# A change to a kernel

A Trainium2 kernel in raw Bass. Each change is traced through the code before it is run; then its result is given, and at the end why.

## The inputs

From the reference program:

~~~python
kernel_name = 'mk_macaron_d1_jaxref_r8_867f2d'
_drawn_inputs = setup_inputs
def setup_inputs(seed: int=0):
    np.random.seed(seed)
    _w = jnp.asarray
    def _L0_attn_setup():
        import jax, jax.numpy as jnp
        import numpy as np
        B, L, D = (2, 256, 128)
        H, HD = (16, 64)
        LD = 32
        key = jax.random.key(seed)
        ks = jax.random.split(key, 6)
        s = lambda fan_in: 1.0 / np.sqrt(fan_in)
        x_bld = jax.random.normal(ks[0], (B, L, D), dtype=jnp.float32)
        Wq = jax.random.normal(ks[1], (D, H, HD), dtype=jnp.float32) * s(D)
        Wkv_down = jax.random.normal(ks[2], (D, LD), dtype=jnp.float32) * s(D)
        Wk_up = jax.random.normal(ks[3], (LD, H, HD), dtype=jnp.float32) * s(LD)
        Wv_up = jax.random.normal(ks[4], (LD, H, HD), dtype=jnp.float32) * s(LD)
        Wout = jax.random.normal(ks[5], (H, HD, D), dtype=jnp.float32) * s(H * HD)
        return {'x_bld': x_bld, 'Wq': Wq, 'Wkv_down': Wkv_down, 'Wk_up': Wk_up, 'Wv_up': Wv_up, 'Wout': Wout}
    _L0_attn_in = _L0_attn_setup()
    def _L0_ffn_setup():
        import jax, jax.numpy as jnp
        import numpy as np
        INT4_QMAX = 7.0
        def simulate_quantize_int4(w):
            scale = jnp.max(jnp.abs(w)) / INT4_QMAX
            q = jnp.clip(jnp.round(w / scale), -8.0, 7.0)
            return q * scale
        key = jax.random.key(seed)
        k_x, k_w, k_bias, k_a, k_b = jax.random.split(key, 5)
        d_in, features, rank = (128, 128, 16)
        x = jax.random.normal(k_x, (4, 1024, d_in), dtype=jnp.float32)
        kernel = jax.random.normal(k_w, (d_in, features), dtype=jnp.float32)
        bias = jax.random.normal(k_bias, (features,), dtype=jnp.float32)
        a = jax.random.normal(k_a, (d_in, rank), dtype=jnp.float32) * (1.0 / np.sqrt(d_in))
        b = jax.random.normal(k_b, (rank, features), dtype=jnp.float32) * 0.01
        return {'x': x, 'kernel': kernel, 'bias': bias, 'a': a, 'b': b}
    _L0_ffn_in = _L0_ffn_setup()
    _d = {'L0_attn_x_bld': _L0_attn_in['x_bld'], 'L0_attn_Wq': _L0_attn_in['Wq'], 'L0_attn_Wkv_down': _L0_attn_in['Wkv_down'], 'L0_attn_Wk_up': _L0_attn_in['Wk_up'], 'L0_attn_Wv_up': _L0_attn_in['Wv_up'], 'L0_attn_Wout': _L0_attn_in['Wout'], 'L0_ffn_kernel': _L0_ffn_in['kernel'], 'L0_ffn_bias': _L0_ffn_in['bias'], 'L0_ffn_a': _L0_ffn_in['a'], 'L0_ffn_b': _L0_ffn_in['b']}
    _x0 = _d['L0_attn_x_bld']
    _d['L0_attn_x_bld'] = jax.random.normal(jax.random.fold_in(jax.random.key(seed), 1), (16, 512, 128), dtype=_x0.dtype)
    del _x0
    return _d
def setup_inputs(seed=0):
    import zlib
    import numpy as np
    out = dict(_drawn_inputs(seed))
    spreads = {}
    factors = {'L0_ffn_a': 8.0, 'L0_ffn_b': 8.0}
    for name, (base, spread) in spreads.items():
        noise = np.random.default_rng([zlib.crc32(name.encode()), seed]).standard_normal(out[name].shape)
        drawn = base * np.exp(spread * noise) if base else spread * noise
        out[name] = jnp.asarray(drawn.astype(out[name].dtype))
    for name, factor in factors.items():
        out[name] = (out[name] * factor).astype(out[name].dtype)
    return out
~~~

## The kernel

This version passes the check below. Parts that the changes do not touch are left out, as marked.

~~~python
from contextlib import ExitStack
import concourse.bass as bass
from concourse import mybir
F32 = mybir.dt.float32
F32R = mybir.dt.float32r
ALU = mybir.AluOpType
ACT = mybir.ActivationFunctionType
AX = mybir.AxisListType
P = 128
B, L, D = 16, 512, 128
H, HD, LD = 16, 64, 32
RANK = 16
TT = L // P
HG = P // LD
G = H // HG
EPS = 1e-5
QMAX = 7.0
MASKED = -3.0e38
ROUND = 1.5 * 2.0 ** 23
KS = 3 * LD
KM = KS + 1
F_UNITS = 9
HALF = H // 2
RING = 3
MAX_TILES = HALF * TT
A_DELAY = 6
A_ORDER = ([(0, i) for i in range(MAX_TILES)] + [(1, i) for i in range(A_DELAY)] + [(0, None)]
           + [(1, i) for i in range(A_DELAY, MAX_TILES)] + [(1, None)])
A_UNITS = len(A_ORDER)
A_TURNS = A_UNITS // RING
MAX_T = [A_ORDER.index((half, None)) for half in range(2)]
T_UNITS = 3
STEPS = G * TT
SCORES = STEPS * HG
DMA = 16
Q_DMAS = 3 * HG
def wait_batch(eng, sem, t, off, per, k):
    if isinstance(t, int):
        if t * per + off * per + k > 0:
            eng.wait_ge(sem, t * per + off * per + k)
    else:
        eng.wait_ge(sem, t * per + (off * per + k))
def nth(par):
    return DMA // 2, DMA - DMA // 2 * par
A_SHARE = [0, 2, 5, 2, 2, 2, 6, 8, 4, 5, 5, 6, 5, 4, 5, 4]
assert sum(A_SHARE) == A_UNITS - 1 and len(A_SHARE) == STEPS
def units_of(s):
    first = sum(A_SHARE[:s])
    return list(range(first, first + A_SHARE[s]))
FRONT_AT = [1, 2, 5, 6, 8, 9, 11, 13, 14]
TAIL_AT = [7, 10, 12]
LAG = 2
BUFS = 4
def macaron_block(nc, x, wq, wkv_down, wk_up, wv_up, wout, ffn_w, ffn_bias, ffn_a, ffn_b, out):
    ctx = ExitStack()
    with ctx:
        def sb(name, shape, dt=F32):
            return ctx.enter_context(nc.sbuf_tensor(name, shape, dt))
        def sem(name):
            return ctx.enter_context(nc.semaphore(name))
        x_tiles = x.rearrange("b (i p) d -> b p i d", p=P)
# ... lines 62 to 64 left out
        wv_in = sb("wv_in", [LD, H * HD])
        wout_in = sb("wout_in", [P, H // 2, D])
        wkv3 = sb("wkv3", [P, 3, LD])
        ffn_in = sb("ffn_in", [P, D])
        a_in = sb("a_in", [P, RANK])
        b_in = sb("b_in", [RANK, D])
        half_bias = sb("half_bias", [P, D])
        identity = sb("identity", [P, P])
        ones = sb("ones", [P, P])
# ... lines 74 to 76 left out
        wq_t = sb("wq_t", [P, H // 2, D])
        wk_t = sb("wk_t", [P, H // 2, LD])
        wv_t = sb("wv_t", [P, H // 2, LD])
        a_t = sb("a_t", [RANK, P])
        w_query = sb("w_query", [P, H // 2, 2, LD])
        w_out = sb("w_out", [P, G, D])
        w_ffn = sb("w_ffn", [P, D])
        absmax = sb("absmax", [P, 4])
        quant = sb("quant", [P, 2, D])
        x_in = sb("x_in", [P, 2, TT, D])
# ... lines 87 to 92 left out
        f_stats = sb("f_stats", [P, 2, TT, 6])
        f_mv = sb("f_mv", [P, 2, TT, 2])
        f_var = sb("f_var", [P, 2, TT])
        f_rstd = sb("f_rstd", [P, 2, TT])
# ... lines 97 to 102 left out
        xn = sb("xn", [P, TT, D])
        xn_t = sb("xn_t", [P, L])
        xn3 = sb("xn3", [P, TT, D])
        xn3_t = sb("xn3_t", [P, L])
        q_high = sb("q_high", [P, G, L], F32R)
        q_low = sb("q_low", [P, G, L], F32R)
        lat_staged = sb("lat_staged", [P, TT, LD])
        keys_staged = sb("keys_staged", [KS, L], F32R)
# ... lines 111 to 120 left out
        banks = [ctx.enter_context(nc.psum_tensor(f"bank{i}", [P, L], F32)) for i in range(8)]
        ring, (aux, score0, score1, y_bank, den_bank) = banks[:RING], banks[RING:]
        scores = [score0, score1]
        w_loaded = sem("w_loaded")
        const_made = sem("const_made")
        w_pe = sem("w_pe")
        w_dve = sem("w_dve")
        w_chain = sem("w_chain")
        x_loaded = [sem("x_loaded0"), sem("x_loaded1")]
        xb_made = sem("xb_made")
        f_dve = sem("f_dve")
        f_moments = sem("f_moments")
        f_pool = sem("f_pool")
        f_rstd_made = sem("f_rstd_made")
        f_normed = sem("f_normed")
        f_full = sem("f_full")
        f_free = sem("f_free")
        qh_made = sem("qh_made")
        kh_made = sem("kh_made")
# ... lines 140 to 166 left out
        def wait_batch_alone(eng, sem, t, off, per, k):
            wait_batch(eng, sem, t, off, per, k)
            eng.sem_inc(waits_passed, 1)
        def stages(t):
            known = isinstance(t, int)
            return [not known or 0 <= t + off < B for off in (0, 1, 2, -1)]
        LOOP_FROM, LOOP_TO = 2, B - 4
        def rounds(eng, one_round):
            for t in range(-2, LOOP_FROM):
                one_round(t, t % 2)
            with eng.Fori(LOOP_FROM, LOOP_TO, 2) as t:
                one_round(t, 0)
                one_round(t + 1, 1)
            for t in range(LOOP_TO, B + 1):
                one_round(t, t % 2)
        block = ctx.enter_context(nc.Block())
        @block.sync
        def _(sp):
            for dst, src in (
                (wq_in[:], wq.rearrange("d h k -> d (h k)")),
                (wk_in[:], wk_up.rearrange("c h k -> c (h k)")),
                (wv_in[:], wv_up.rearrange("c h k -> c (h k)")),
                (wout_in[:], wout.rearrange("(g e) k o -> (e k) g o", e=2)),
                (ffn_in[:], ffn_w), (a_in[:], ffn_a), (b_in[:], ffn_b),
                (wkv3[:, 0, :], wkv_down), (wkv3[:, 1, :], wkv_down), (wkv3[:, 2, :], wkv_down),
                (half_bias[:], ffn_bias.rearrange("(o f) -> o f", o=1).broadcast_to([P, D])),
            ):
                sp.dma_start(dst, src).then_inc(w_loaded, DMA)
            sp.dma_start(x_in[:, 0], x_tiles[0]).then_inc(x_loaded[0], DMA)
            def one_round(t, par):
                attend, top, prep, end = stages(t)
                def place_max(half):
                    wait_batch_alone(sp, a_free[MAX_T[half] % RING], t, 1 - half, A_TURNS, MAX_T[half] // RING + 1)
                    dst = q_stack[(1 + half + par) % 2][KS:KM, half * HALF:(half + 1) * HALF, :]
                    sp.dma_start(dst.rearrange("o h (i q) -> o (h i) q", q=P).bitcast(F32),
                                 max_t[half][:].bitcast(F32)).then_inc(max_landed[half], DMA)
                if attend:
                    place_max(1)
                if top:
                    wait_batch_alone(sp, f_free, t, 1, F_UNITS, 9)
                    wait_batch_alone(sp, pv_done, t, -1, STEPS, STEPS)
                    sp.dma_start(lat[1 - par][:], lat_staged[:]).then_inc(lat_landed, DMA)
                if end:
                    wait_batch_alone(sp, x1_saved[1 - par], t, -1, *nth(1 - par))
                    wait_batch_alone(sp, t_free, t, -2, T_UNITS, 1)
                    sp.dma_start(x1_back[:], out_tiles[t - 1]).then_inc(x1_loaded, DMA)
                if not isinstance(t, int) or t + 3 < B:
                    wait_batch_alone(sp, f_normed, t, 1, 2, 1)
                    wait_batch_alone(sp, xb_made, t, 1, 1, 1)
                    sp.dma_start(x_in[:, 1 - par], x_tiles[t + 3]).then_inc(x_loaded[1 - par], DMA)
                if prep:
                    wait_batch_alone(sp, f_free, t, 2, F_UNITS, 2)
                    sp.dma_start(out_tiles[t + 2], x1[:, par]).then_inc(x1_saved[par], DMA)
                def stack_queries(half):
                    wait_batch_alone(sp, f_free, t, 2, F_UNITS, 3 + 2 * (half + 1))
                    wait_batch_alone(sp, s_full, t, 0, SCORES, SCORES // 2 * (half + 1))
                    g0 = 2 * half
                    for e in range(HG):
                        for part, src in enumerate((q_high, q_high, q_low)):
                            dst = q_stack[par][part * LD:(part + 1) * LD, g0 * HG:(g0 + 2) * HG, :]
                            dst = dst.rearrange("c (g e) l -> c g e l", e=HG)[:, :, e, :]
                            sp.dma_start(dst.bitcast(F32), src[e * LD:(e + 1) * LD, g0:g0 + 2, :].bitcast(F32)).then_inc(q_stacked[half], DMA)
                if prep:
                    stack_queries(0)
                if top:
                    place_max(0)
                if end:
                    wait_batch_alone(sp, t_free, t, -1, T_UNITS, 3)
                    sp.dma_start(out_tiles[t - 1], x3[:]).then_inc(out_stored, DMA)
                if prep:
                    wait_batch_alone(sp, f_free, t, 2, F_UNITS, 8)
                    wait_batch_alone(sp, s_full, t, 0, SCORES, SCORES)
                    sp.dma_start(keys[par][0:KS, :].bitcast(F32), keys_staged[:].bitcast(F32)).then_inc(keys_landed, DMA)
                    stack_queries(1)
# ... lines 241 to 260 left out
            def one_round(t, par):
                attend, top, prep, end = stages(t)
                def scale_and_bias(moments, per, off, mv, var, rstd, shift, chain, links, done):
                    wait_batch_alone(pool, moments, t, off, per, per)
                    nc.gpsimd.tensor_scalar(var, mv[:, :, 1], EPS, None, ALU.add).then_inc(chain, 1)
                    nc.gpsimd.tensor_scalar(shift[:, 0], mv[:, :, 0], -1.0, None, ALU.mult).then_inc(chain, 1)
                    wait_batch(pool, chain, t, off, links, links - 1)
                    nc.gpsimd.tensor_tensor(rstd, var, neg_half[:], ALU.pow).then_inc(chain, 1)
                    wait_batch(pool, chain, t, off, links, links)
                    nc.gpsimd.tensor_tensor(shift[:, 1], shift[:, 0], rstd, ALU.mult).then_inc(done, 1)
                def scale_y(g):
                    wait_batch(pool, den_made, t, -1, TT + G, TT + 1 + g)
                    if g == 0:
                        wait_batch(pool, y_free, t, -1, G, G)
                    nc.gpsimd.tensor_tensor(y_norm[:, g, :], y_sb[:, g, :], y_norm[:, g, :], ALU.mult).then_inc(y_normed, 1)
                for s in range(STEPS):
                    if prep and s == 0:
                        wait_batch_alone(pool, f_moments, t, 2, 2, 1)
                        nc.gpsimd.tensor_scalar(f_var[:, 0], f_mv[:, 0, :, 1], EPS, None, ALU.add).then_inc(f_pool, 1)
                        wait_batch(pool, f_pool, t, 2, 4, 1)
                        nc.gpsimd.tensor_tensor(f_rstd[:, 0], f_var[:, 0], neg_half[:], ALU.pow).then_inc(f_rstd_made, 1)
                        wait_batch(pool, f_free, t, 1, F_UNITS, 2)
                        nc.gpsimd.tensor_tensor(xb[:], x_in[:, par], half_bias[:, None, :].broadcast_to([P, TT, D]),
                                                ALU.add).then_inc(xb_made, 1)
                    if prep and s == FRONT_AT[1] + 2:
                        wait_batch(pool, f_normed, t, 1, 2, 2)
                        scale_and_bias(f_moments, 2, 2, f_mv[:, 1], f_var[:, 1], f_rstd[:, 1], f_shift,
                                       f_pool, 4, f_rstd_made)
                    if end and s == LAG + 3:
                        scale_y(0)
                        scale_y(1)
                    if end and s == LAG + 4:
                        scale_y(2)
                        scale_y(3)
                    if end and s == TAIL_AT[0] + 2:
                        wait_batch(pool, t_normed, t, -2, 1, 1)
                        scale_and_bias(t_moments, 1, -1, t_mv, t_var[:], t_rstd[:], t_shift, t_pool, 3, t_rstd_made)
                    if attend:
                        n = min(P, L)
                        wait_batch_alone(pool, exp_done, t, 0, SCORES, HG * (s + 1))
                        diag = probs[s % BUFS][:, :, 0:n]
                        nc.gpsimd.affine_select(out=diag, in_=diag, compare_op=ALU.is_ge, fill=0.0, base=0,
                                                pattern=[[0, HG], [1, n]], channel_multiplier=-1).then_inc(p_ready, 1)
                    if end and s == TAIL_AT[1]:
                        wait_batch(pool, t_free, t, -1, T_UNITS, 1)
                        nc.gpsimd.tensor_tensor(x2b[:], x2[:], half_bias[:, None, :].broadcast_to([P, TT, D]),
                                                ALU.add).then_inc(x2b_made, 1)
            rounds(pool, one_round)
        @block.scalar
        def _(act):
            def one_round(t, par):
                attend, top, prep, end = stages(t)
                def read_max(half):
                    v = MAX_T[half]
                    wait_batch(act, a_full, t, 1 - half, A_UNITS, v + 1)
                    wait_batch(act, max_landed[half], t, 1 - half, DMA, 0)
                    nc.scalar.activation(max_t[half][:], ring[v % RING][0:MAX_TILES, 0:P], ACT.Copy,
                                         scale=-1.0).then_inc(a_free[v % RING], 1)
                def exp(s, e):
                    n = L - P * (s % TT)
                    u = HG * s + e
                    wait_batch(act, s_full, t, 0, SCORES, u + 1)
                    if e == 0:
                        wait_batch(act, pv_done, t, 0, STEPS, s - BUFS + 1)
                    nc.scalar.activation(probs[s % BUFS][:, e, 0:n], scores[u % 2][:, 0:n], ACT.Exp).then_inc(exp_done, 1)
                def read_y(off, g):
                    wait_batch(act, y_full, t, off, G, g + 1)
                    wait_batch(act, y_normed, t, off - 1, G, g + 1)
                    nc.scalar.activation(y_sb[:, g, :], y_bank[:], ACT.Copy).then_inc(y_free, 1)
                def normalise(dst, src, rstd, shift, tiles):
                    for i in tiles:
                        last = nc.scalar.activation(dst[:, i, :], src[:, i, :], ACT.Identity, bias=shift[:, 1, i:i + 1],
                                                    scale=rstd[:, i:i + 1])
                    return last
                for s in range(STEPS):
# ... lines 336 to 353 left out
                    if end and s - 1 == TAIL_AT[1]:
                        wait_batch(act, t_full, t, -1, T_UNITS, 2)
                        nc.scalar.activation(xn3_t[:], aux[:], ACT.Copy).then_inc(t_free, 1)
                    if prep and s - 1 in FRONT_AT:
                        u = FRONT_AT.index(s - 1)
                        wait_batch(act, f_full, t, 2, F_UNITS, u + 1)
                        if u in (0, 2):
                            nc.scalar.activation(xn_t[:], aux[:], ACT.Copy).then_inc(f_free, 1)
                        elif 3 <= u < 3 + G:
                            wait_batch(act, q_stacked[(u - 3) // 2], t, 2, Q_DMAS * DMA, 0)
                            nc.scalar.activation(q_high[:, u - 3, :], aux[:], ACT.Copy).then_inc(qh_made, 1)
                        elif u == 3 + G:
                            wait_batch(act, keys_landed, t, 2, DMA, 0)
                            nc.scalar.activation(keys_staged[:], aux[0:KS, :], ACT.Copy).then_inc(kh_made, 1)
                        elif u == 4 + G:
                            wait_batch(act, lat_landed, t, 2, DMA, 0)
                            nc.scalar.activation(lat_staged[:].rearrange("p i c -> p (i c)"), aux[:, 0:TT * LD],
                                                 ACT.Copy).then_inc(f_free, 1)
                    if prep and s == FRONT_AT[2]:
                        normalise(xn, x1[:, par], f_rstd[:, 1], f_shift, range(TT // 2, TT)).then_inc(f_normed, 1)
                    if end and s == TAIL_AT[1]:
                        normalise(xn3, x2, t_rstd, t_shift, range(TT // 2, TT)).then_inc(t_normed, 1)
# ... lines 376 to 383 left out
            rounds(act, one_round)
        @block.tensor
        def _(pe):
            pe.wait_ge(w_loaded, 11 * DMA)
            pe.wait_ge(const_made, 9 + G)
            for j in range(H // 2):
                nc.tensor.transpose(ring[j // 4][:, (j % 4) * P:(j % 4 + 1) * P], wq_in[:, j * P:(j + 1) * P], identity[:])
                nc.tensor.transpose(ring[2][:, j * LD:(j + 1) * LD], wk_in[:, j * P:(j + 1) * P], identity[0:LD, 0:LD])
                nc.tensor.transpose(aux[:, j * LD:(j + 1) * LD], wv_in[:, j * P:(j + 1) * P], identity[0:LD, 0:LD])
            nc.tensor.transpose(score0[0:RANK, 0:P], a_in[:], identity[:]).then_inc(w_pe, 1)
            pe.wait_ge(w_dve, 2)
            nc.tensor.transpose(score1[0:1, 0:P], absmax[:, 0:1], identity[:]).then_inc(w_pe, 1)
            nc.tensor.matmul(score0[:, 0:D], a_t[:], b_in[:], start=True, stop=True)
            for odd, (q_bank, o_bank) in enumerate(((ring[2], y_bank), (aux, den_bank))):
                rows = slice(odd * HD, (odd + 1) * HD)
                for j in range(H // 2):
                    e, g = (2 * j + odd) % HG, (2 * j + odd) // HG
                    nc.tensor.matmul(q_bank[:, j * LD:(j + 1) * LD], wq_t[rows, j, :], wk_t[rows, j, :],
                                     start=True, stop=True)
                    last = nc.tensor.matmul(o_bank[e * LD:(e + 1) * LD, g * D:(g + 1) * D], wv_t[rows, j, :],
                                            wout_in[rows, j, :], start=True, stop=True)
            last.then_inc(w_pe, 1)
            pe.wait_ge(w_dve, 3)
            nc.tensor.matmul(score1[:, 0:1], ones[0:1, :], absmax[0:1, 2:3], start=True, stop=True).then_inc(w_pe, 1)
            pe.wait_ge(w_dve, 4)
            def one_round(t, par):
                attend, top, prep, end = stages(t)
                def score(s, e):
                    g, j = divmod(s, TT)
                    u = HG * s + e
                    if e == 0 and j == 0 and g % 2 == 0:
                        wait_batch(pe, max_landed[g // 2], t, 0, DMA, DMA)
                    wait_batch(pe, exp_done, t, 0, SCORES, u - 1)
                    nc.tensor.matmul(scores[u % 2][:, 0:L - P * j], keys[par][:, j * P:(j + 1) * P],
                                     q_stack[par][:, g * HG + e, j * P:L], start=True, stop=True).then_inc(s_full, 1)
                def weigh_latents(off, s):
                    g, j = divmod(s, TT)
                    wait_batch(pe, p_ready, t, off, STEPS, s + 1)
                    if s == 0:
                        wait_batch(pe, lat_landed, t, off, DMA, DMA)
                    if j == 0:
                        wait_batch(pe, y_free, t, off, G, g)
                    for e in range(HG):
                        last = nc.tensor.matmul(y_bank[e * LD:(e + 1) * LD, j * P:L], lat[(par + off) % 2][:, j, :],
                                         probs[s % BUFS][:, e, 0:L - P * j], start=(j == 0), stop=(j == TT - 1))
                    if j == TT - 1:
                        last.then_inc(y_full, 1)
                def weigh_ones(off, s):
                    g, j = divmod(s, TT)
                    if s == 0:
                        wait_batch(pe, den_free, t, off, 1, 0)
                    for e in range(HG):
                        last = nc.tensor.matmul(den_bank[e * LD:(e + 1) * LD, j * P:L], group_ones[:, g, :],
                                                probs[s % BUFS][:, e, 0:L - P * j], start=(s == 0), stop=(s == STEPS - 1))
                    last.then_inc(pv_done, 1)
                def max_unit(v):
                    half, i = A_ORDER[v]
                    off, bank = 1, ring[v % RING]
                    if v == MAX_T[1]:
                        off = 0
                    wait_batch(pe, a_free[v % RING], t, off, A_TURNS, v // RING)
                    if i is None:
                        for w in (v - 1, v - 2) if half else ():
                            wait_batch(pe, a_free[w % RING], t, off, A_TURNS, w // RING + 1)
                        nc.tensor.transpose(bank[0:MAX_TILES, 0:P], maxima[:, half * MAX_TILES:(half + 1) * MAX_TILES],
                                            identity[:]).then_inc(a_full, 1)
                        return
                    if i == 0:
                        wait_batch(pe, q_stacked[half], t, 1, Q_DMAS * DMA, Q_DMAS * DMA)
                        if half == 0:
                            wait_batch(pe, keys_landed, t, 1, DMA, DMA)
                    h, j = half * HALF + i // TT, i % TT
                    nc.tensor.matmul(bank[:, 0:P * (j + 1)], q_stack[1 - par][0:KS, h, j * P:(j + 1) * P],
                                     keys[1 - par][0:KS, 0:P * (j + 1)], start=True, stop=True).then_inc(a_full, 1)
                def front_unit(u):
                    wait_batch(pe, f_free, t, 2, F_UNITS, u)
                    turns = sum(s <= FRONT_AT[u] for s in TAIL_AT)
                    if end:
                        wait_batch(pe, t_free, t, -1, T_UNITS, turns)
                    if u in (0, 2):
                        wait_batch(pe, f_normed, t, 2, 2, 1 + u // 2)
                        for i in range(TT):
                            last = nc.tensor.transpose(aux[:, i * P:(i + 1) * P], xn[:, i, :], identity[:])
                    elif u == 1:
                        for i in range(TT):
                            last = nc.tensor.matmul(aux[:, i * D:(i + 1) * D], xn_t[:, i * P:(i + 1) * P], w_ffn[:],
                                                    start=True, stop=True)
                    elif u < 7:
                        w = w_query[:, 2 * (u - 3):2 * (u - 2)].rearrange("p j e c -> p (j e c)")
                        last = nc.tensor.matmul(aux[:], w, xn_t[:], start=True, stop=True)
                    elif u == 7:
                        last = nc.tensor.matmul(aux[0:KS, :], wkv3[:].rearrange("p r c -> p (r c)"), xn_t[:],
                                                start=True, stop=True)
                    else:
                        for i in range(TT):
                            last = nc.tensor.matmul(aux[:, i * LD:(i + 1) * LD], xn_t[:, i * P:(i + 1) * P],
                                                    wkv3[:, 0, :], start=True, stop=True)
                    last.then_inc(f_full, 1)
                def tail_waits(u):
                    wait_batch(pe, t_free, t, -1, T_UNITS, u)
                    if prep:
                        turns = sum(s < TAIL_AT[u] for s in FRONT_AT)
                        wait_batch(pe, f_free, t, 2, F_UNITS, turns)
                    elif u == 0:
                        pe.wait_ge(f_free, F_UNITS * B)
                def project_out(i):
                    if i == 0:
                        tail_waits(0)
                        wait_batch(pe, y_normed, t, -1, G, G)
                    for g in range(G):
                        last = nc.tensor.matmul(aux[:, i * D:(i + 1) * D], y_norm[:, g, i * P:(i + 1) * P],
                                                w_out[:, g, :], start=(g == 0), stop=(g == G - 1))
                    if i == TT - 1:
                        last.then_inc(t_full, 1)
                def tail_unit(u):
                    tail_waits(u)
                    if u == 1:
                        wait_batch(pe, t_normed, t, -1, 1, 1)
                        for i in range(TT):
                            last = nc.tensor.transpose(aux[:, i * P:(i + 1) * P], xn3[:, i, :], identity[:])
                    else:
                        for i in range(TT):
                            last = nc.tensor.matmul(aux[:, i * D:(i + 1) * D], xn3_t[:, i * P:(i + 1) * P], w_ffn[:],
                                                    start=True, stop=True)
                    last.then_inc(t_full, 1)
# ... lines 509 to 511 left out
                    def max_units(slot):
                        for n, v in enumerate(tiles):
                            if n * slots // len(tiles) == slot:
                                max_unit(v)
# ... lines 516 to 548 left out
        def _(dve):
            nc.vector.memset(keys[0][KS:KM, :].bitcast(F32), 1.0).then_inc(const_made, 1)
            nc.vector.memset(keys[1][KS:KM, :].bitcast(F32), 1.0).then_inc(const_made, 1)
            dve.wait_ge(w_loaded, 11 * DMA)
            nc.vector.tensor_scalar(half_bias[:], half_bias[:], 0.5, None, ALU.mult).then_inc(w_dve, 1)
            nc.vector.tensor_reduce(absmax[:, 0:1], ffn_in[:], AX.X, ALU.max, apply_absolute_value=True)
            dve.wait_ge(w_pe, 1)
            for i in range(2):
                nc.vector.tensor_copy(wq_t[:, i * 4:(i + 1) * 4, :].rearrange("p j d -> p (j d)"), ring[i][:])
            nc.vector.tensor_copy(wk_t[:].rearrange("p j c -> p (j c)"), ring[2][:, 0:H // 2 * LD])
            nc.vector.tensor_copy(wv_t[:].rearrange("p j c -> p (j c)"), aux[:, 0:H // 2 * LD])
            nc.vector.tensor_copy(a_t[:], score0[0:RANK, 0:P]).then_inc(w_dve, 1)
            dve.wait_ge(w_pe, 2)
            chain = [0]
            def link(ins):
                chain[0] += 1
                ins.then_inc(w_chain, 1)
                dve.wait_ge(w_chain, chain[0])
            link(nc.vector.tensor_reduce(absmax[0:1, 1:2], score1[0:1, 0:P], AX.X, ALU.max))
            nc.vector.tensor_scalar(absmax[0:1, 2:3], absmax[0:1, 1:2], 1.0 / QMAX, None, ALU.mult).then_inc(w_dve, 1)
            dve.wait_ge(w_pe, 3)
            for odd, (q_bank, o_bank) in enumerate(((ring[2], y_bank), (aux, den_bank))):
                nc.vector.tensor_scalar(w_query[:, :, odd, :], q_bank[:, 0:H // 2 * LD].rearrange("p (j c) -> p j c", c=LD),
                                        HD ** -0.5, None, ALU.mult)
                for e in (odd, odd + 2):
                    rows = slice(e * LD, (e + 1) * LD)
                    nc.vector.tensor_copy(w_out[rows].rearrange("p g o -> p (g o)"), o_bank[rows, :])
            dve.wait_ge(w_pe, 4)
            link(nc.vector.tensor_copy(absmax[:, 3:4], score1[:, 0:1]))
            link(nc.vector.reciprocal(absmax[:, 1:2], absmax[:, 3:4]))
            link(nc.vector.tensor_scalar(quant[:, 0], ffn_in[:], absmax[:, 1:2], ROUND, ALU.mult, ALU.add))
            link(nc.vector.tensor_scalar(quant[:, 1], quant[:, 0], -ROUND, QMAX, ALU.add, ALU.min))
            link(nc.vector.tensor_scalar(quant[:, 0], quant[:, 1], -QMAX - 1.0, absmax[:, 3:4], ALU.max, ALU.mult))
            link(nc.vector.tensor_tensor(quant[:, 1], score0[:, 0:D], quant[:, 0], ALU.add))
            nc.vector.tensor_scalar(w_ffn[:], quant[:, 1], 0.5, None, ALU.mult).then_inc(w_dve, 1)
            def one_round(t, par):
                attend, top, prep, end = stages(t)
                def statistics(src, stats, chain):
                    for i in range(TT):
                        last = nc.vector.bn_stats(stats[:, i, :], src[:, i, :])
                    last.then_inc(chain, 1)
                def moments(stats, mv, chain, per, k, off, done):
                    wait_batch_alone(dve, chain, t, off, per, k)
                    for i in range(TT):
                        last = nc.vector.bn_aggr(mv[:, i, :], stats[:, i, :])
                    last.then_inc(done, 1)
                def max_unit(v):
                    half, i = A_ORDER[v]
                    if i is None:
                        return
                    h, j = half * HALF + i // TT, i % TT
                    n = P * (j + 1)
                    wait_batch_alone(dve, a_full, t, 1, A_UNITS, v + 1)
                    bank = ring[v % RING][:, 0:n]
                    nc.vector.tensor_tensor_reduce(out=bank, in0=bank, in1=corner[:, L - n:],
                                                   scale=1.0, scalar=MASKED, op0=ALU.add, op1=ALU.max,
                                                   accum_out=maxima[:, h * TT + j:h * TT + j + 1]).then_inc(a_free[v % RING], 1)
                def invert(k):
                    if k == 0:
                        wait_batch(dve, den_free, t, -1, 1, 1)
                    part = slice(k * P, (k + 1) * P)
                    nc.vector.reciprocal(den_inv[:, part], den[:, part]).then_inc(den_made, 1)
                def spread(g):
                    if g == 0:
                        wait_batch_alone(dve, den_made, t, -1, TT + G, TT)
                    nc.vector.stream_shuffle(y_norm[:, g, :], den_inv[:], [g] * LD).then_inc(den_made, 1)
                for s in range(STEPS):
                    tiles = units_of(s) if top else []
                    for v in tiles[:1]:
                        max_unit(v)
                    if prep and s == 0:
                        wait_batch(dve, x_loaded[par], t, 2, *nth(par))
                        statistics(x_in[:, par], f_stats[:, 0], f_dve)
                        moments(f_stats[:, 0], f_mv[:, 0], f_dve, 2, 1, 2, f_moments)
                    if prep and s == 1:
                        wait_batch(dve, f_rstd_made, t, 2, 2, 1)
                        wait_batch(dve, f_full, t, 1, F_UNITS, 3)
                        for i in range(TT):
                            last = nc.vector.tensor_scalar(xn[:, i, :], x_in[:, par, i, :], f_mv[:, 0, i, 0:1],
                                                           f_rstd[:, 0, i:i + 1], ALU.subtract, ALU.mult)
                        last.then_inc(f_normed, 1)
                    if prep and s == FRONT_AT[1] + 1:
                        wait_batch(dve, f_full, t, 2, F_UNITS, 2)
                        wait_batch(dve, xb_made, t, 2, 1, 1)
                        wait_batch(dve, x1_saved[par], t, 0, *nth(par))
                        nc.vector.tensor_tensor(x1[:, par].rearrange("p i d -> p (i d)"), aux[:],
                                                xb[:].rearrange("p i d -> p (i d)"), ALU.add).then_inc(f_free, 1)
                    if end:
# ... lines 637 to 647 left out
                        elif s == TAIL_AT[2] + 1:
                            wait_batch(dve, t_full, t, -1, T_UNITS, 3)
                            wait_batch(dve, x2b_made, t, -1, 1, 1)
                            wait_batch(dve, out_stored, t, -1, DMA, 0)
                            nc.vector.tensor_tensor(x3[:].rearrange("p i d -> p (i d)"), aux[:],
                                                    x2b[:].rearrange("p i d -> p (i d)"), ALU.add).then_inc(t_free, 1)
                    for v in tiles[1:2]:
                        max_unit(v)
                    if prep and s == FRONT_AT[1] + 1:
                        wait_batch(dve, f_free, t, 2, F_UNITS, 2)
                        statistics(x1[:, par], f_stats[:, 1], f_dve)
                    if end and s == TAIL_AT[0] + 1:
                        wait_batch(dve, t_free, t, -1, T_UNITS, 1)
                        statistics(x2, t_stats, t_dve)
                    if end and s == LAG + 2:
                        spread(0)
                    if end and s == LAG + 3:
                        spread(3)
                    for v in tiles[2:3]:
                        max_unit(v)
                    if prep and s - 1 in FRONT_AT[3:3 + G]:
                        g = FRONT_AT.index(s - 1) - 3
                        wait_batch(dve, qh_made, t, 2, G, g + 1)
                        nc.vector.tensor_tensor(q_low[:, g, :], aux[:], q_high[:, g, :].bitcast(F32),
                                                ALU.subtract).then_inc(f_free, 1)
                    if prep and s == FRONT_AT[3 + G] + 1:
                        wait_batch(dve, kh_made, t, 2, 1, 1)
                        low = keys_staged[LD:2 * LD, :]
                        nc.vector.tensor_tensor(low, aux[LD:2 * LD, :], low.bitcast(F32),
                                                ALU.subtract).then_inc(f_free, 1)
                    if prep and s == FRONT_AT[1] + 1:
                        moments(f_stats[:, 1], f_mv[:, 1], f_dve, 2, 2, 2, f_moments)
                    if end and s == TAIL_AT[0] + 1:
# ... lines 681 to 692 left out
_INS = ['L0_attn_x_bld', 'L0_attn_Wq', 'L0_attn_Wkv_down', 'L0_attn_Wk_up', 'L0_attn_Wv_up', 'L0_attn_Wout',
        'L0_ffn_kernel', 'L0_ffn_bias', 'L0_ffn_a', 'L0_ffn_b']
_OUTS = [((16, 512, 128), 'float32')]
def kernel(**inputs):
# ... lines 697 to 702 left out
    for name in _INS:
        a = _np.ascontiguousarray(inputs[name])
        arrays[f"in_{name}_dram"] = a
        args.append(nc.dram_tensor(f"in_{name}_dram", a.shape, _mybir.dt.from_np(a.dtype), kind="ExternalInput").ap())
    for i, (shape, dtype) in enumerate(_OUTS):
        dt = _mybir.dt.from_np(_np.dtype(dtype))
        args.append(nc.dram_tensor(f"out_{i}_dram", shape, dt, kind="ExternalOutput").ap())
# ... lines 710 to 714 left out
~~~

## The check

Each version is built for the chip and then run in the instruction-level simulator with its race detector on. The run must end, and the outputs must be finite and agree with the reference within bounds. A version can fail by a data race, a semaphore race, a deadlock, NaN or inf, wrong values, a read of memory that it has not written, or a refusal by the build. The simulator fills memory that was never written with NaN and refuses most reads of bytes that still belong to an earlier tile.

## Change 1, to the kernel above

~~~diff
--- before.py
+++ after.py
@@ -121,6 +121,7 @@
         banks = [ctx.enter_context(nc.psum_tensor(f"bank{i}", [P, L], F32)) for i in range(8)]
         ring, (aux, score0, score1, y_bank, den_bank) = banks[:RING], banks[RING:]
         scores = [score0, score1]
+        ffn_loaded = sem("ffn_loaded")
         w_loaded = sem("w_loaded")
         const_made = sem("const_made")
         w_pe = sem("w_pe")
@@ -170,6 +171,11 @@
         def stages(t):
             known = isinstance(t, int)
             return [not known or 0 <= t + off < B for off in (0, 1, 2, -1)]
+        def is_first(t):
+            return isinstance(t, int) and t == -2
+        def front_bank(t, u):
+            own = (score0, score1, y_bank, den_bank)
+            return own[u - 3] if is_first(t) and 3 <= u < 3 + G else aux
         LOOP_FROM, LOOP_TO = 2, B - 4
         def rounds(eng, one_round):
             for t in range(-2, LOOP_FROM):
@@ -182,17 +188,20 @@
         block = ctx.enter_context(nc.Block())
         @block.sync
         def _(sp):
+            sp.dma_start(x_in[:, 0], x_tiles[0]).then_inc(x_loaded[0], DMA)
+            for dst, src in (
+                (ffn_in[:], ffn_w), (a_in[:], ffn_a), (b_in[:], ffn_b),
+                (half_bias[:], ffn_bias.rearrange("(o f) -> o f", o=1).broadcast_to([P, D])),
+            ):
+                sp.dma_start(dst, src).then_inc(ffn_loaded, DMA)
             for dst, src in (
                 (wq_in[:], wq.rearrange("d h k -> d (h k)")),
                 (wk_in[:], wk_up.rearrange("c h k -> c (h k)")),
                 (wv_in[:], wv_up.rearrange("c h k -> c (h k)")),
                 (wout_in[:], wout.rearrange("(g e) k o -> (e k) g o", e=2)),
-                (ffn_in[:], ffn_w), (a_in[:], ffn_a), (b_in[:], ffn_b),
                 (wkv3[:, 0, :], wkv_down), (wkv3[:, 1, :], wkv_down), (wkv3[:, 2, :], wkv_down),
-                (half_bias[:], ffn_bias.rearrange("(o f) -> o f", o=1).broadcast_to([P, D])),
             ):
                 sp.dma_start(dst, src).then_inc(w_loaded, DMA)
-            sp.dma_start(x_in[:, 0], x_tiles[0]).then_inc(x_loaded[0], DMA)
             def one_round(t, par):
                 attend, top, prep, end = stages(t)
                 def place_max(half):
@@ -358,16 +367,16 @@
                         u = FRONT_AT.index(s - 1)
                         wait_batch(act, f_full, t, 2, F_UNITS, u + 1)
                         if u in (0, 2):
-                            nc.scalar.activation(xn_t[:], aux[:], ACT.Copy).then_inc(f_free, 1)
+                            nc.scalar.activation(xn_t[:], front_bank(t, u)[:], ACT.Copy).then_inc(f_free, 1)
                         elif 3 <= u < 3 + G:
                             wait_batch(act, q_stacked[(u - 3) // 2], t, 2, Q_DMAS * DMA, 0)
-                            nc.scalar.activation(q_high[:, u - 3, :], aux[:], ACT.Copy).then_inc(qh_made, 1)
+                            nc.scalar.activation(q_high[:, u - 3, :], front_bank(t, u)[:], ACT.Copy).then_inc(qh_made, 1)
                         elif u == 3 + G:
                             wait_batch(act, keys_landed, t, 2, DMA, 0)
-                            nc.scalar.activation(keys_staged[:], aux[0:KS, :], ACT.Copy).then_inc(kh_made, 1)
+                            nc.scalar.activation(keys_staged[:], front_bank(t, u)[0:KS, :], ACT.Copy).then_inc(kh_made, 1)
                         elif u == 4 + G:
                             wait_batch(act, lat_landed, t, 2, DMA, 0)
-                            nc.scalar.activation(lat_staged[:].rearrange("p i c -> p (i c)"), aux[:, 0:TT * LD],
+                            nc.scalar.activation(lat_staged[:].rearrange("p i c -> p (i c)"), front_bank(t, u)[:, 0:TT * LD],
                                                  ACT.Copy).then_inc(f_free, 1)
                     if prep and s == FRONT_AT[2]:
                         normalise(xn, x1[:, par], f_rstd[:, 1], f_shift, range(TT // 2, TT)).then_inc(f_normed, 1)
@@ -384,17 +393,22 @@
             rounds(act, one_round)
         @block.tensor
         def _(pe):
-            pe.wait_ge(w_loaded, 11 * DMA)
+            pe.wait_ge(ffn_loaded, 4 * DMA)
             pe.wait_ge(const_made, 9 + G)
+            nc.tensor.transpose(score0[0:RANK, 0:P], a_in[:], identity[:])
+            pe.wait_ge(w_dve, 2)
+            nc.tensor.transpose(score1[0:1, 0:P], absmax[:, 0:1], identity[:]).then_inc(w_pe, 1)
+            pe.wait_ge(w_loaded, 7 * DMA)
             for j in range(H // 2):
                 nc.tensor.transpose(ring[j // 4][:, (j % 4) * P:(j % 4 + 1) * P], wq_in[:, j * P:(j + 1) * P], identity[:])
                 nc.tensor.transpose(ring[2][:, j * LD:(j + 1) * LD], wk_in[:, j * P:(j + 1) * P], identity[0:LD, 0:LD])
-                nc.tensor.transpose(aux[:, j * LD:(j + 1) * LD], wv_in[:, j * P:(j + 1) * P], identity[0:LD, 0:LD])
-            nc.tensor.transpose(score0[0:RANK, 0:P], a_in[:], identity[:]).then_inc(w_pe, 1)
-            pe.wait_ge(w_dve, 2)
-            nc.tensor.transpose(score1[0:1, 0:P], absmax[:, 0:1], identity[:]).then_inc(w_pe, 1)
+                last = nc.tensor.transpose(aux[:, j * LD:(j + 1) * LD], wv_in[:, j * P:(j + 1) * P], identity[0:LD, 0:LD])
+            last.then_inc(w_pe, 1)
+            pe.wait_ge(w_dve, 3)
             nc.tensor.matmul(score0[:, 0:D], a_t[:], b_in[:], start=True, stop=True)
-            for odd, (q_bank, o_bank) in enumerate(((ring[2], y_bank), (aux, den_bank))):
+            nc.tensor.matmul(score1[:, 0:1], ones[0:1, :], absmax[0:1, 2:3], start=True, stop=True).then_inc(w_pe, 1)
+            pe.wait_ge(w_dve, 4)
+            for odd, (q_bank, o_bank) in enumerate(((ring[0], y_bank), (ring[1], den_bank))):
                 rows = slice(odd * HD, (odd + 1) * HD)
                 for j in range(H // 2):
                     e, g = (2 * j + odd) % HG, (2 * j + odd) // HG
@@ -403,9 +417,7 @@
                     last = nc.tensor.matmul(o_bank[e * LD:(e + 1) * LD, g * D:(g + 1) * D], wv_t[rows, j, :],
                                             wout_in[rows, j, :], start=True, stop=True)
             last.then_inc(w_pe, 1)
-            pe.wait_ge(w_dve, 3)
-            nc.tensor.matmul(score1[:, 0:1], ones[0:1, :], absmax[0:1, 2:3], start=True, stop=True).then_inc(w_pe, 1)
-            pe.wait_ge(w_dve, 4)
+            pe.wait_ge(w_dve, 5)
             def one_round(t, par):
                 attend, top, prep, end = stages(t)
                 def score(s, e):
@@ -456,27 +468,32 @@
                     nc.tensor.matmul(bank[:, 0:P * (j + 1)], q_stack[1 - par][0:KS, h, j * P:(j + 1) * P],
                                      keys[1 - par][0:KS, 0:P * (j + 1)], start=True, stop=True).then_inc(a_full, 1)
                 def front_unit(u):
-                    wait_batch(pe, f_free, t, 2, F_UNITS, u)
+                    bank = front_bank(t, u)
+                    if is_first(t) and 3 <= u <= 3 + G:
+                        pe.wait_ge(w_dve, 6)
+                        pe.wait_ge(f_free, 3)
+                    else:
+                        wait_batch(pe, f_free, t, 2, F_UNITS, u)
                     turns = sum(s <= FRONT_AT[u] for s in TAIL_AT)
                     if end:
                         wait_batch(pe, t_free, t, -1, T_UNITS, turns)
                     if u in (0, 2):
                         wait_batch(pe, f_normed, t, 2, 2, 1 + u // 2)
                         for i in range(TT):
-                            last = nc.tensor.transpose(aux[:, i * P:(i + 1) * P], xn[:, i, :], identity[:])
+                            last = nc.tensor.transpose(bank[:, i * P:(i + 1) * P], xn[:, i, :], identity[:])
                     elif u == 1:
                         for i in range(TT):
-                            last = nc.tensor.matmul(aux[:, i * D:(i + 1) * D], xn_t[:, i * P:(i + 1) * P], w_ffn[:],
+                            last = nc.tensor.matmul(bank[:, i * D:(i + 1) * D], xn_t[:, i * P:(i + 1) * P], w_ffn[:],
                                                     start=True, stop=True)
                     elif u < 7:
                         w = w_query[:, 2 * (u - 3):2 * (u - 2)].rearrange("p j e c -> p (j e c)")
-                        last = nc.tensor.matmul(aux[:], w, xn_t[:], start=True, stop=True)
+                        last = nc.tensor.matmul(bank[:], w, xn_t[:], start=True, stop=True)
                     elif u == 7:
-                        last = nc.tensor.matmul(aux[0:KS, :], wkv3[:].rearrange("p r c -> p (r c)"), xn_t[:],
+                        last = nc.tensor.matmul(bank[0:KS, :], wkv3[:].rearrange("p r c -> p (r c)"), xn_t[:],
                                                 start=True, stop=True)
                     else:
                         for i in range(TT):
-                            last = nc.tensor.matmul(aux[:, i * LD:(i + 1) * LD], xn_t[:, i * P:(i + 1) * P],
+                            last = nc.tensor.matmul(bank[:, i * LD:(i + 1) * LD], xn_t[:, i * P:(i + 1) * P],
                                                     wkv3[:, 0, :], start=True, stop=True)
                     last.then_inc(f_full, 1)
                 def tail_waits(u):
@@ -549,31 +566,32 @@
         def _(dve):
             nc.vector.memset(keys[0][KS:KM, :].bitcast(F32), 1.0).then_inc(const_made, 1)
             nc.vector.memset(keys[1][KS:KM, :].bitcast(F32), 1.0).then_inc(const_made, 1)
-            dve.wait_ge(w_loaded, 11 * DMA)
+            dve.wait_ge(ffn_loaded, 4 * DMA)
             nc.vector.tensor_scalar(half_bias[:], half_bias[:], 0.5, None, ALU.mult).then_inc(w_dve, 1)
-            nc.vector.tensor_reduce(absmax[:, 0:1], ffn_in[:], AX.X, ALU.max, apply_absolute_value=True)
-            dve.wait_ge(w_pe, 1)
-            for i in range(2):
-                nc.vector.tensor_copy(wq_t[:, i * 4:(i + 1) * 4, :].rearrange("p j d -> p (j d)"), ring[i][:])
-            nc.vector.tensor_copy(wk_t[:].rearrange("p j c -> p (j c)"), ring[2][:, 0:H // 2 * LD])
-            nc.vector.tensor_copy(wv_t[:].rearrange("p j c -> p (j c)"), aux[:, 0:H // 2 * LD])
-            nc.vector.tensor_copy(a_t[:], score0[0:RANK, 0:P]).then_inc(w_dve, 1)
-            dve.wait_ge(w_pe, 2)
+            nc.vector.tensor_reduce(absmax[:, 0:1], ffn_in[:], AX.X, ALU.max, apply_absolute_value=True).then_inc(w_dve, 1)
+            dve.wait_ge(x_loaded[0], DMA)
+            for i in range(TT):
+                last = nc.vector.bn_stats(f_stats[:, 0, i, :], x_in[:, 0, i, :])
+            last.then_inc(f_dve, 1)
+            dve.wait_ge(f_dve, 1)
+            for i in range(TT):
+                last = nc.vector.bn_aggr(f_mv[:, 0, i, :], f_stats[:, 0, i, :])
+            last.then_inc(f_moments, 1)
             chain = [0]
             def link(ins):
                 chain[0] += 1
                 ins.then_inc(w_chain, 1)
                 dve.wait_ge(w_chain, chain[0])
+            dve.wait_ge(w_pe, 1)
+            nc.vector.tensor_copy(a_t[:], score0[0:RANK, 0:P])
             link(nc.vector.tensor_reduce(absmax[0:1, 1:2], score1[0:1, 0:P], AX.X, ALU.max))
             nc.vector.tensor_scalar(absmax[0:1, 2:3], absmax[0:1, 1:2], 1.0 / QMAX, None, ALU.mult).then_inc(w_dve, 1)
+            dve.wait_ge(w_pe, 2)
+            for i in range(2):
+                nc.vector.tensor_copy(wq_t[:, i * 4:(i + 1) * 4, :].rearrange("p j d -> p (j d)"), ring[i][:])
+            nc.vector.tensor_copy(wk_t[:].rearrange("p j c -> p (j c)"), ring[2][:, 0:H // 2 * LD])
+            nc.vector.tensor_copy(wv_t[:].rearrange("p j c -> p (j c)"), aux[:, 0:H // 2 * LD]).then_inc(w_dve, 1)
             dve.wait_ge(w_pe, 3)
-            for odd, (q_bank, o_bank) in enumerate(((ring[2], y_bank), (aux, den_bank))):
-                nc.vector.tensor_scalar(w_query[:, :, odd, :], q_bank[:, 0:H // 2 * LD].rearrange("p (j c) -> p j c", c=LD),
-                                        HD ** -0.5, None, ALU.mult)
-                for e in (odd, odd + 2):
-                    rows = slice(e * LD, (e + 1) * LD)
-                    nc.vector.tensor_copy(w_out[rows].rearrange("p g o -> p (g o)"), o_bank[rows, :])
-            dve.wait_ge(w_pe, 4)
             link(nc.vector.tensor_copy(absmax[:, 3:4], score1[:, 0:1]))
             link(nc.vector.reciprocal(absmax[:, 1:2], absmax[:, 3:4]))
             link(nc.vector.tensor_scalar(quant[:, 0], ffn_in[:], absmax[:, 1:2], ROUND, ALU.mult, ALU.add))
@@ -581,6 +599,20 @@
             link(nc.vector.tensor_scalar(quant[:, 0], quant[:, 1], -QMAX - 1.0, absmax[:, 3:4], ALU.max, ALU.mult))
             link(nc.vector.tensor_tensor(quant[:, 1], score0[:, 0:D], quant[:, 0], ALU.add))
             nc.vector.tensor_scalar(w_ffn[:], quant[:, 1], 0.5, None, ALU.mult).then_inc(w_dve, 1)
+            dve.wait_ge(f_rstd_made, 1)
+            for i in range(TT):
+                last = nc.vector.tensor_scalar(xn[:, i, :], x_in[:, 0, i, :], f_mv[:, 0, i, 0:1], f_rstd[:, 0, i:i + 1],
+                                               ALU.subtract, ALU.mult)
+            last.then_inc(f_normed, 1)
+            dve.wait_ge(w_pe, 4)
+            for odd, (q_bank, o_bank) in enumerate(((ring[0], y_bank), (ring[1], den_bank))):
+                last = nc.vector.tensor_scalar(w_query[:, :, odd, :],
+                                               q_bank[:, 0:H // 2 * LD].rearrange("p (j c) -> p j c", c=LD),
+                                               HD ** -0.5, None, ALU.mult)
+                for e in (odd, odd + 2):
+                    rows = slice(e * LD, (e + 1) * LD)
+                    last = nc.vector.tensor_copy(w_out[rows].rearrange("p g o -> p (g o)"), o_bank[rows, :])
+            last.then_inc(w_dve, 1)
             def one_round(t, par):
                 attend, top, prep, end = stages(t)
                 def statistics(src, stats, chain):
@@ -616,11 +648,11 @@
                     tiles = units_of(s) if top else []
                     for v in tiles[:1]:
                         max_unit(v)
-                    if prep and s == 0:
+                    if prep and s == 0 and not is_first(t):
                         wait_batch(dve, x_loaded[par], t, 2, *nth(par))
                         statistics(x_in[:, par], f_stats[:, 0], f_dve)
                         moments(f_stats[:, 0], f_mv[:, 0], f_dve, 2, 1, 2, f_moments)
-                    if prep and s == 1:
+                    if prep and s == 1 and not is_first(t):
                         wait_batch(dve, f_rstd_made, t, 2, 2, 1)
                         wait_batch(dve, f_full, t, 1, F_UNITS, 3)
                         for i in range(TT):
@@ -653,6 +685,16 @@
                                                     x2b[:].rearrange("p i d -> p (i d)"), ALU.add).then_inc(t_free, 1)
                     for v in tiles[1:2]:
                         max_unit(v)
+                    if prep and s - 1 in FRONT_AT[3:3 + G]:
+                        g = FRONT_AT.index(s - 1) - 3
+                        wait_batch(dve, qh_made, t, 2, G, g + 1)
+                        nc.vector.tensor_tensor(q_low[:, g, :], front_bank(t, 3 + g)[:], q_high[:, g, :].bitcast(F32),
+                                                ALU.subtract).then_inc(f_free, 1)
+                    if prep and s == FRONT_AT[3 + G] + 1:
+                        wait_batch(dve, kh_made, t, 2, 1, 1)
+                        low = keys_staged[LD:2 * LD, :]
+                        nc.vector.tensor_tensor(low, front_bank(t, 3 + G)[LD:2 * LD, :], low.bitcast(F32),
+                                                ALU.subtract).then_inc(f_free, 1)
                     if prep and s == FRONT_AT[1] + 1:
                         wait_batch(dve, f_free, t, 2, F_UNITS, 2)
                         statistics(x1[:, par], f_stats[:, 1], f_dve)
@@ -665,16 +707,6 @@
                         spread(3)
                     for v in tiles[2:3]:
                         max_unit(v)
-                    if prep and s - 1 in FRONT_AT[3:3 + G]:
-                        g = FRONT_AT.index(s - 1) - 3
-                        wait_batch(dve, qh_made, t, 2, G, g + 1)
-                        nc.vector.tensor_tensor(q_low[:, g, :], aux[:], q_high[:, g, :].bitcast(F32),
-                                                ALU.subtract).then_inc(f_free, 1)
-                    if prep and s == FRONT_AT[3 + G] + 1:
-                        wait_batch(dve, kh_made, t, 2, 1, 1)
-                        low = keys_staged[LD:2 * LD, :]
-                        nc.vector.tensor_tensor(low, aux[LD:2 * LD, :], low.bitcast(F32),
-                                                ALU.subtract).then_inc(f_free, 1)
                     if prep and s == FRONT_AT[1] + 1:
                         moments(f_stats[:, 1], f_mv[:, 1], f_dve, 2, 2, 2, f_moments)
                     if end and s == TAIL_AT[0] + 1:
~~~

### Trace

1. Hunks in order.
 - New semaphore `ffn_loaded`; helpers `is_first` and `front_bank`.
 - SP: `x_in[:, 0]` loads first, then four loads on `ffn_loaded`, then seven on `w_loaded`.
 - ACT: front copies read `front_bank(t, u)`.
 - PE preamble: a_in and absmax transposes first, then the weight transposes; `q_bank` becomes `ring[0]`/`ring[1]`; final wait is `w_dve` 5.
 - `front_unit`: in round -2, units 3..7 wait `w_dve` 6 and `f_free` 3.
 - DVE preamble: reordered, with tile 0's statistics and `xn` added.
 - DVE round: `s == 0` and `s == 1` work skipped at t = -2; the low-part subtractions move ahead of the third max unit.

2. Load counts. `ffn_loaded` gets ffn_in, a_in, b_in and half_bias, so 64 = `4 * DMA`. `w_loaded` gets wq, wk, wv, wout and three wkv3, so 112 = `7 * DMA`. Both totals are full counts, which the Trainium skill's DMA page requires before data counts as landed. The DVE preamble reads only half_bias, ffn_in and x_in directly from DMA, and it waits for `ffn_loaded` and `x_loaded[0]`. PE reads wq_in, wk_in, wv_in, wout_in and wkv3 after `w_loaded` 112. Pool's preamble is left out, so any wait there on `w_loaded` cannot be seen.

3. `w_dve` renumbered: half_bias 1, absmax column 0 2, absmax[0,2] 3, wv_t 4, w_ffn 5, last w_out 6. `w_pe`: absmax transpose 1, last wv transpose 2, score1 matmul 3, last weight product 4.
 - PE transposes absmax after 2.
 - It multiplies a_t and overwrites score0 and score1 after 3. The a_t copy and the row reduce come before increment 3, and the reduce's `link` wait lies between them and it.
 - It reads wq_t, wk_t and wv_t after 4, and w_ffn after 5.

4. Can the two preambles wait on each other? PE: w_dve 2 → w_pe 1 → w_loaded → w_pe 2 → w_dve 3 → w_pe 3 → w_dve 4 → w_pe 4 → w_dve 5. DVE: 1, 2 → w_pe 1 → 3 → w_pe 2 → 4 → w_pe 3 → 5 → f_rstd_made → w_pe 4 → 6. DVE's 3 needs only w_pe 1, its 4 only w_pe 2, and its 5 only w_pe 3. `f_rstd_made` 1 needs Pool's first round step, which needs `f_moments` 1, issued before all of that. No cycle appears.

5. Preamble banks. `ring[0]` and `ring[1]` hold wq transposes that DVE copies before increment 4, and PE overwrites them only after waiting 4. The matmuls from rows 0..63 go to ring[0]/y_bank and those from rows 64..127 to ring[1]/den_bank, so different row tiles do not share a bank. During the quantisation DVE reads score0/score1 while PE writes ring[0], ring[1], y_bank and den_bank: the banks are disjoint.

6. Early statistics. `x_loaded[0]` 16 is what `wait_batch` computed for t = -2: -16 + (16 + 16) - 16 with nth(0), giving 16. `f_dve` reaches 1 before bn_aggr, and `f_moments` 1 releases Pool. `xn` is written after `f_rstd_made` 1, and `f_normed` becomes 1, which is what unit 0 waits for: -4 + 4 + 1. The skipped `f_full` wait was -18 + 9 + 3, below zero, so nothing was lost. The scalar f_mv is also safe: `f_rstd_made` follows `f_moments`, which gives the wait that the Trainium skill's VectorE page says a same-engine read-after-write needs.

7. Could the second load of `x_in[:, 0]` land too early? At t = -1, SP waits `f_normed` 1 and `xb_made` 1 before loading tile 2 there. Both readers have then finished and the early `x_loaded[0]` wait has passed. At t = -2 SP fills `x_in[:, 1]`, another slot. The half-scaled half_bias is older on DVE than `f_moments`, and Pool waits for that before `xb`.

8. Round -2 banks. Units 3, 4, 5, 6 use score0, score1, y_bank, den_bank; unit 7 fails `u < 7` and uses aux; unit 8 uses aux. Waiting `f_free` 3 covers unit 2's ACT read of aux and makes xn_t ready. The four own banks were last read by DVE in quantisation (before 5) or in the w_out copies (6), and `w_dve` 6 is waited. The same 6 covers w_query. Unit 8 waits `f_free` 8, so unit 7's DVE read of aux has ended.

9. Does running ahead blur `f_free`? Increment 1 is ACT, 2 is DVE, 3 is ACT, 4..8 are DVE in order, 9 is ACT after PE's unit 8, itself gated on 8. PE's units 3..7 start only after 3. SP's thresholds 5, 7 and 8 therefore still mean q_low 0..1, q_low 2..3 and the keys. `f_full` comes from PE alone and counts in order.

10. ACT and DVE both read an own bank. DVE waits `qh_made` g+1, incremented by the ACT copy of that bank, so the two reads do not overlap. The Trainium skill's PSUM page counts even read against read as a collision, but here they are ordered, and PE's concurrent write is to the next bank.

11. Later owners of those banks. Scores and latents first write score0, score1, y_bank and den_bank at t = 0; PE has passed `f_free` 8 in round -2's unit 8. Ring banks are rewritten at t = -1 by max units, after `w_dve` 6. At t = -1, `is_first` is false and unit 0 waits `f_free` 9, so aux is clear. The loop's t is not an int, so `is_first` is false there.

12. Moved subtractions. They run at s = 7, 9, 10, 12, 14, after two max units of that step instead of three. Could PE stall on ring slots that DVE now frees later? Step 7 has 8 units; with two freed, PE can issue n = 0..4 and stalls at n = 5, where before it stalled at n = 6. A cycle would need ACT's copy of unit 3 to sit behind an exp whose score follows n = 5 on PE. The front unit belongs to step 6 by its `FRONT_AT` slot, ahead of these. How ACT's exps and PE's slots interleave is left out, so this stays open rather than shown as a fault.

13. Operands. ACT and DVE may read any PSUM bank; each subtraction has one PSUM tensor input, and keys_staged rows LD..2*LD match aux rows 32..63. `lat_staged` still reads aux.

14. Weighing. No printed line gives a race, stale read or miscount. The riskiest new access is unit 5's and 6's write to y_bank and den_bank, closed by `pe.wait_ge(w_dve, 6)`. The remaining doubt is a hang from the moved subtractions or from unseen Pool waits. The forecast is a pass.

Verdict before the run: it passes the check (chance of passing: 80 in 100).

### Result

The version passed the check.

## Why change 1 passed

A near version failed with a semaphore race:

~~~text
SemaphoreRace: Activation (I-1537) increments semaphore 115:f_free from 8 to 9 and is not ordered after SP (I-71)'s wait for it >= 5, which can be met by DVE (I-8090) (incremented it to 4), DVE (I-8092) (incremented it to 5) and also by DVE (I-8090) (incremented it to 4) and this update: on hardware the wait may pass after either.
~~~

From that version to this one:

~~~diff
--- before.py
+++ after.py
@@ -175,6 +175,6 @@
             return isinstance(t, int) and t == -2
         def front_bank(t, u):
-            own = (score0, score1, y_bank, den_bank, aux, ring[0])
-            return own[u - 3] if is_first(t) and u >= 3 else aux
+            own = (score0, score1, y_bank, den_bank)
+            return own[u - 3] if is_first(t) and 3 <= u < 3 + G else aux
         LOOP_FROM, LOOP_TO = 2, B - 4
         def rounds(eng, one_round):
@@ -470,5 +470,5 @@
                 def front_unit(u):
                     bank = front_bank(t, u)
-                    if is_first(t) and u >= 3:
+                    if is_first(t) and 3 <= u <= 3 + G:
                         pe.wait_ge(w_dve, 6)
                         pe.wait_ge(f_free, 3)
~~~

The semaphore `f_free` is raised by two engines. ACT makes increments 1, 3 and 9, and DVE makes 2 and 4 to 8. SP's `stack_queries(0)` waits at t = -2 for 5, meaning DVE has written `q_low` for g = 0 and 1. The early start of round -2 lets units run ahead on a wait of 3, so ACT's last increment must stay behind the DVE increments that SP's wait counts, or behind that wait itself.

`if is_first(t) and 3 <= u <= 3 + G:` does this. With G = 4 it covers units 3 to 7 only. Unit 8 takes `wait_batch(pe, f_free, t, 2, F_UNITS, u)`, which is -18 + 18 + 8 = 8. PE then raises `f_full`, ACT copies to `lat_staged`, and its increment can only be the ninth.

In the near version `u >= 3` put unit 8 on the wait of 3 as well. ACT could then finish unit 8 while DVE's subtractions lagged. That is the message: with DVE at 4, "this update" also meets SP's wait of 5. SP could then send `q_low` for g = 1 before DVE wrote it (not run).

The rule, that a wait must not be met by different unordered increments, comes from the message; the counts come from the code.

On a chip. No chip run of this version is shown, and a pass in the simulator leaves that open.

The trace in hindsight. The forecast was right. Step 9 decided it: "9 is ACT after PE's unit 8, itself gated on 8". Recounted, SP's thresholds there are 5, 7 and 8, as stated. Step 8 gives the same gate for `aux`. Step 14 ranks the `y_bank` and `den_bank` writes as riskiest; the near version broke at step 9's place instead.

Step 6 is false in "-16 + (16 + 16) - 16 with nth(0), giving 16": that sum is 0. `nth(0)` is (8, 16), so the wait is -16 + 16 + 16 = 16. Its conclusion stands.

Steps 2, 12 and 14 left doubts on omitted lines: Pool's preamble waits and the interleaving of ring slots after the moved subtractions. The run ended without deadlock, which settles them for the simulator.

To carry over. When a change lets some units of a pipeline skip the wait that kept them in sequence, list every engine that raises the shared counter. Keep the full wait on the first unit whose increment comes from another engine, or order that increment after each wait that does not count it; otherwise an earlier threshold can be met by the wrong increment.
